# A change to a kernel

A Trainium2 kernel in raw Bass. Each change is traced through the code before it is run; then its result is given, and at the end why.

## The inputs

The reference program's inputs, by name, type and shape:

~~~text
x: float32 [6250, 256]
src: int32 [106250]
dst: int32 [106250]
edge_attr_64: float32 [106250, 64]
L0_gnn_W: float32 [256, 512]
L0_gnn_b: float32 [256]
L1_gnn_W: float32 [256, 256]
L1_gnn_W_e: float32 [64, 256]
L1_gnn_att_src: float32 [8, 32]
L1_gnn_att_dst: float32 [8, 32]
L1_gnn_att_edge: float32 [8, 32]
L1_gnn_bias: float32 [256]
L1_gnn_gamma: float32 [256]
L1_gnn_beta: float32 [256]
~~~

## The kernel

This version passes the check below. Parts that the changes do not touch are left out, as marked.

~~~python
import concourse.bass as bass
from concourse import mybir
from contextlib import ExitStack
P = 128
N, D, E, EDIM = 6250, 256, 106250, 64
HEADS = 8
C = D // HEADS
GROUP = 16
GROUPS = -(-E // (P * GROUP))
TILES = GROUP * GROUPS
BLOCKS = -(-N // P)
CHUNKS = 7
ROWS = CHUNKS * P
ACC = BLOCKS * P + P
XROW = D + HEADS
WIDE = XROW + HEADS
FULL, LEFT = E // P, E % P
BIG = 1.0e30
LN_EPS = 1.0e-5
fp32 = mybir.dt.float32
i32 = mybir.dt.int32
ALU = mybir.AluOpType
ACT = mybir.ActivationFunctionType
AX = mybir.AxisListType
ENGINE = mybir.EngineType
def wait(engine, semaphore, value):
    if isinstance(value, int) and value <= 0:
        return
    engine.wait_ge(semaphore, value)
class Order:
    def __init__(self, engine, semaphore, start):
        self.engine, self.semaphore, self.start, self.steps = engine, semaphore, start, 0
    def did(self, instruction):
        instruction.then_inc(self.semaphore, 1)
        self.steps += 1
    def settle(self):
        wait(self.engine, self.semaphore, self.start + self.steps)
def cols(start, size):
    return bass.ds(start, size) if not isinstance(start, int) else slice(start, start + size)
def tile_bases(nc, base_row, engine, first_tile):
    _, values = nc.values_load_multi_w_load_instructions(
        base_row[0:1, cols(first_tile, GROUP)], engines=(engine,), min_val=0, max_val=N,
        skip_runtime_bounds_check_because="they are node numbers, at most N for the padding")
    return values
def gnn_kernel(nc, x, src, dst, edge_attr, w0, b0, w1, w_e, att_src, att_dst, att_edge, bias, gamma, beta, out):
    ctx = ExitStack()
    with ctx:
        def sb(name, shape, dt=fp32):
            return ctx.enter_context(nc.sbuf_tensor(name, shape, dt))
        def sem(name):
            return ctx.enter_context(nc.semaphore(name))
        z_dram = nc.dram_tensor("z_dram", (BLOCKS * P, D), fp32).ap()
        x1_dram = nc.dram_tensor("x1_dram", (BLOCKS * P, D), fp32).ap()
        xp_dram = nc.dram_tensor("xp_dram", (BLOCKS * P, XROW), fp32).ap()
        adst_dram = nc.dram_tensor("adst_dram", (ACC, HEADS), fp32).ap()
        cut_dram = nc.dram_tensor("cut_dram", (ROWS * P,), fp32)
        PS = [ctx.enter_context(nc.psum_tensor(f"bank{i}", [P, 512], fp32)) for i in range(8)]
        acc = sb("acc", [P, 3, ACC])
        srcT = sb("srcT", [P, ROWS], i32)
        relT = sb("relT", [P, ROWS])
        base_row = sb("base_row", [1, ROWS], i32)
        a_edge = sb("a_edge", [P, TILES * HEADS])
        ident = sb("ident", [P, P])
        iota = sb("iota", [P, P])
        head_of = sb("head_of", [P, HEADS])
        tile_of = sb("tile_of", [P, GROUP])
        head_row = sb("head_row", [HEADS, P])
        spread = sb("spread", [P, 3, P])
        region = sb("region", [P, 4 * GROUP * XROW])
        taken = [0]
        def carve(*shape):
            size = 1
            for n in shape:
                size *= n
            v = region[:, taken[0]:taken[0] + size]
            taken[0] += size
            if len(shape) == 2:
                v = v.rearrange("p (a b) -> p a b", a=shape[0])
            if len(shape) == 3:
                v = v.rearrange("p (a b c) -> p a b c", a=shape[0], b=shape[1])
            return v
# ... lines 82 to 85 left out
        v_edge = carve(2 * HEADS)
        ones = carve(P)
        rdeg = carve(BLOCKS)
        contB = carve(ROWS)
        shared = taken[0]
        dcur = carve(CHUNKS, P)
        dprev = carve(CHUNKS, P)
        srcf = carve(CHUNKS, P)
        diff = carve(CHUNKS, P)
        cut = carve(CHUNKS, P)
        rel = carve(CHUNKS, P)
        cont = carve(CHUNKS)
        w0_in = carve(2, 2 * D)
        w1_in = carve(2, D)
        we_in = carve(D)
        att_b = carve(3, D)
        prod = carve(3, D)
        d_i = sb("d_i", [P, 3, CHUNKS * P], i32) if False else None
        ints = region[:, taken[0]:taken[0] + 3 * ROWS].bitcast(i32).rearrange("p (a c e) -> p a c e", a=3, c=CHUNKS)
        taken[0] += 3 * ROWS
        assert taken[0] <= 4 * GROUP * XROW, taken[0]
        with ExitStack() as phase:
            blank = phase.enter_context(nc.semaphore("index_blank"))
            loaded = phase.enter_context(nc.semaphore("index_loaded"))
            weights = phase.enter_context(nc.semaphore("weights_loaded"))
            made = phase.enter_context(nc.semaphore("constants_made"))
            cast = phase.enter_context(nc.semaphore("vector_steps"))
            turned = phase.enter_context(nc.semaphore("indices_turned"))
            wturned = phase.enter_context(nc.semaphore("weights_turned"))
            stored = phase.enter_context(nc.semaphore("cuts_stored"))
            maskt = phase.enter_context(nc.semaphore("masks_turned"))
            block = phase.enter_context(nc.Block())
            SRC, CUR, PREV = range(3)
            CASTS, WEIGHTS_READY = 6, 0
            @block.gpsimd
            def _(pool):
                nc.gpsimd.memset(ints[:, SRC, :, :], 0)
                nc.gpsimd.memset(ints[:, CUR, :, :], N)
                nc.gpsimd.memset(ints[:, PREV, :, :], N).then_inc(blank, 1)
                pool.wait_ge(blank, 1)
                nc.gpsimd.memset(ints[0:1, PREV, 0, 0:1], -1).then_inc(blank, 1)
                nc.gpsimd.memset(ones, 1.0)
                nc.gpsimd.memset(v_edge, 0.0)
                nc.gpsimd.iota(iota[:, :], [[1, P]], base=0, channel_multiplier=0,
                               allow_small_or_imprecise_dtypes=True)
                nc.gpsimd.memset(ident[:, :], 0.0).then_inc(made, 1)
                pool.wait_ge(made, 1)
                nc.gpsimd.affine_select(out=ident[:, :], in_=ident[:, :], compare_op=ALU.not_equal, fill=1.0,
                                        base=0, pattern=[[-1, P]], channel_multiplier=1).then_inc(made, 1)
                nc.gpsimd.memset(acc[:, :, :], 0.0).then_inc(made, 1)
            @block.sync
            def _(sp):
                sp.wait_ge(blank, 2)
                whole = 6 * P * P
                rest = FULL - 6 * P
                def rows(first, n):
                    return n * P
                for which, array in ((SRC, src), (CUR, dst)):
                    sp.dma_start(ints[:, which, 0:6, :], array[0:whole].rearrange("(c t e) -> t c e", c=6, e=P)).then_inc(loaded, 16)
                    sp.dma_start(ints[0:rest, which, 6, :], array[whole:FULL * P].rearrange("(t e) -> t e", e=P)).then_inc(loaded, 16)
                    sp.dma_start(ints[rest:rest + 1, which, 6, 0:LEFT], array[FULL * P:E].rearrange("(t e) -> t e", t=1)).then_inc(loaded, 16)
                sp.dma_start(ints[0:1, PREV, 0, 1:P], dst[0:P - 1].rearrange("(t e) -> t e", t=1)).then_inc(loaded, 16)
                sp.dma_start(ints[1:P, PREV, 0, :], dst[P - 1:P - 1 + (P - 1) * P].rearrange("(t e) -> t e", e=P)).then_inc(loaded, 16)
                sp.dma_start(ints[:, PREV, 1:6, :], dst[P * P - 1:whole - 1].rearrange("(c t e) -> t c e", c=5, e=P)).then_inc(loaded, 16)
                sp.dma_start(ints[0:rest, PREV, 6, :], dst[whole - 1:FULL * P - 1].rearrange("(t e) -> t e", e=P)).then_inc(loaded, 16)
                sp.dma_start(ints[rest:rest + 1, PREV, 6, 0:LEFT + 1], dst[FULL * P - 1:E].rearrange("(t e) -> t e", t=1)).then_inc(loaded, 16)
                sp.wait_ge(cast, CASTS)
                sp.dma_start(cut_dram.ap().rearrange("(c t e) -> t c e", c=CHUNKS, e=P), cut).then_inc(stored, 16)
                sp.wait_ge(stored, 16)
            @block.scalar
            def _(act):
                act.dma_start(w0_in, w0.rearrange("(k p) i -> p k i", p=P)).then_inc(weights, 16)
                act.dma_start(w1_in, w1.rearrange("(k p) o -> p k o", p=P)).then_inc(weights, 16)
                act.dma_start(we_in[0:EDIM, :], w_e[:, :]).then_inc(weights, 16)
                act.dma_start(we_in[EDIM:2 * EDIM, :], w_e[:, :]).then_inc(weights, 16)
                for n, att in enumerate((att_src, att_dst, att_edge)):
                    act.dma_start(att_b[:, n, :], att.rearrange("h c -> (h c)").partition_broadcast(P)).then_inc(weights, 16)
                act.dma_start(b0_all, b0.partition_broadcast(P)).then_inc(weights, 16)
                act.wait_ge(turned, 1)
                for n in range(2):
                    width = 4 * P if n == 0 else 3 * P
                    nc.scalar.copy(relT[:, 4 * P * n:4 * P * n + width], PS[n][:, 0:width])
                    nc.scalar.copy(srcT[:, 4 * P * n:4 * P * n + width], PS[2 + n][:, 0:width])
                    nc.scalar.copy(contB[:, 4 * P * n:4 * P * n + width], PS[4 + n][:, 0:width])
                    nc.scalar.copy(base_row[0:1, 4 * P * n:4 * P * n + width], PS[6 + n][0:1, 0:width])
                act.drain().then_inc(maskt, 1)
                act.wait_ge(wturned, 1)
                nc.scalar.copy(w_self[:, :, :].rearrange("p a b -> p (a b)"), PS[0][:, :])
                nc.scalar.copy(w_agg[:, :, :].rearrange("p a b -> p (a b)"), PS[1][:, :])
                nc.scalar.copy(head_row[:, :], PS[2][0:HEADS, 0:P])
            @block.vector
            def _(dve):
                order = Order(dve, cast, 0)
                dve.wait_ge(loaded, 16 * 11)
                order.did(nc.vector.tensor_copy(srcf, ints[:, SRC, :, :]))
                order.did(nc.vector.tensor_copy(dcur, ints[:, CUR, :, :]))
                order.did(nc.vector.tensor_copy(dprev, ints[:, PREV, :, :]))
                order.settle()
                order.did(nc.vector.tensor_tensor(rel, dcur, dcur[:, :, 0:1].to_broadcast([P, CHUNKS, P]), ALU.subtract))
                order.did(nc.vector.tensor_tensor(diff, dcur, dprev, ALU.subtract))
                order.settle()
                order.did(nc.vector.tensor_scalar(cut, diff, -BIG, None, ALU.mult))
                assert order.steps == CASTS
                order.did(nc.vector.tensor_scalar(cont, diff[:, :, 0], -1.0, 1.0, ALU.mult, ALU.add))
                dve.wait_ge(made, 2)
                th = ident[:, :].rearrange("p (t h) -> p t h", h=HEADS)
                order.did(nc.vector.tensor_reduce(head_of[:, :], th.rearrange("p t h -> p h t"), AX.X, ALU.add))
                order.did(nc.vector.tensor_reduce(tile_of[:, :], th, AX.X, ALU.add))
                order.settle()
                for k in range(2):
                    order.did(nc.vector.tensor_copy(spread[:, k, :].rearrange("p (h c) -> p h c", c=C),
                                                    head_of[:, 4 * k:4 * k + 4].unsqueeze(2).to_broadcast([P, 4, C])))
                order.did(nc.vector.tensor_copy(spread[:, 2, 0:HEADS], head_of[:, :]))
                order.did(nc.vector.memset(spread[:, 2, HEADS:P], 0.0))
                dve.wait_ge(weights, 16 * 8)
                for n in range(2):
                    order.did(nc.vector.tensor_copy(w_wide[:, :, 0:D], w1_in) if n == 0 else
                              nc.vector.tensor_tensor(prod[:, 2, :], we_in, att_b[:, 2, :], ALU.mult))
                for n in range(2):
                    for k in range(2):
                        order.settle()
                        order.did(nc.vector.tensor_tensor(prod[:, k, :], w1_in[:, k, :], att_b[:, n, :], ALU.mult))
                        order.settle()
                        order.did(nc.vector.tensor_reduce(w_wide[:, k, D + HEADS * n:D + HEADS * (n + 1)],
                                                          prod[:, k, :].rearrange("p (h c) -> p h c", c=C), AX.X, ALU.add))
                for n in range(2):
                    half = slice(EDIM * n, EDIM * (n + 1))
                    order.did(nc.vector.tensor_reduce(v_edge[half, HEADS * n:HEADS * (n + 1)],
                                                      prod[half, 2, :].rearrange("p (h c) -> p h c", c=C), AX.X, ALU.add))
                order.settle()
            @block.tensor
            def _(pe):
                pe.wait_ge(made, 2)
                pe.wait_ge(cast, CASTS + 1)
                for c in range(CHUNKS):
                    at = slice(P * (c % 4), P * (c % 4) + P)
                    nc.tensor.transpose(PS[c // 4][:, at], rel[:, c, :], ident[:, :])
                    nc.tensor.transpose(PS[2 + c // 4][:, at], srcf[:, c, :], ident[:, :])
                    nc.tensor.matmul(PS[4 + c // 4][:, at], cont[:, c:c + 1].to_broadcast([P, P]), ident[:, :], start=True, stop=True)
                    last = nc.tensor.transpose(PS[6 + c // 4][0:1, at], dcur[:, c, 0:1], ident[:, :])
                last.then_inc(turned, 1)
                pe.wait_ge(maskt, 1)
                pe.wait_ge(weights, 16 * 8)
                pe.wait_ge(cast, CASTS + 3)
                for i in range(4):
                    for o in range(2):
                        nc.tensor.transpose(PS[i // 2][:, D * (i % 2) + P * o:D * (i % 2) + P * (o + 1)],
                                            w0_in[:, o, P * i:P * (i + 1)], ident[:, :])
                nc.tensor.transpose(PS[2][0:HEADS, 0:P], head_of[:, :], ident[:, :]).then_inc(wturned, 1)
        taken[0] = shared
        HALF = GROUP // 2
        ring = carve(2, GROUP, D)
        onehot = sb("onehot", [P, 2 * GROUP, P])
        edge_in = carve(2, GROUP * EDIM)
        edgeT = carve(2, 512)
        x_in = carve(2, D)
        xT = carve(2, D)
        z_out = carve(2, D)
        idx = sb("idx", [P, 4, GROUP], i32)
        assert taken[0] <= 4 * GROUP * XROW, taken[0]
        AGG = PS[0:4]
        TE, AE, ZB = PS[4:6], PS[6], PS[7]
        last_rows = N - (BLOCKS - 1) * P
        with ExitStack() as phase:
            def psem(name):
                return phase.enter_context(nc.semaphore(name))
# ... lines 252 to 269 left out
            def pairs(engine, body):
                for u in range(2):
                    body(u, u, 0)
                with engine.Fori(1, 24) as i:
                    for u in range(2):
                        body(2 * i + u, u, i)
                for s in range(48, GROUPS):
                    body(s, s % 2, s // 2)
            def has_block(s):
                return not isinstance(s, int) or s < BLOCKS
            @block.gpsimd
            def _(pool):
                def group(s, u, i):
                    wait(pool, idx_ready, s + 1)
                    for h in range(2):
                        wait(pool, agg_ready, GROUP * (s - 2) + HALF * (h + 1))
                        pool.sem_inc(gate, 1)
                        for t in range(HALF * h, HALF * (h + 1)):
                            nc.gpsimd.indirect_dma_start(
                                out=ring[:, u, t, :], out_offset=None, in_=x[:, :],
                                in_offset=bass.IndirectOffsetOnAxis(ap=idx[:, u, t:t + 1], axis=0),
                            ).then_inc(gathered[u][h], 16)
                pairs(pool, group)
# ... lines 293 to 384 left out
            def _(act):
                def group(s, u, i):
                    bases = tile_bases(nc, base_row, ENGINE.Activation, GROUP * s)
                    for t in range(GROUP):
                        if t == 1 and has_block(s):
                            act.wait_ge(xt_ready, s + 1)
                            wait(act, z_ready, s - 1)
                            nc.scalar.copy(xT[:, u, :], ZB[:, 0:D]).then_inc(xt_copied, 1)
                        act.wait_ge(agg_ready, GROUP * s + t + 1)
                        wait(act, acc_copied, GROUP * s + t)
                        act.sem_inc(gate, 1)
                        nc.scalar.copy(acc[:, :, bass.ds(bases[t] + 1, P - 1)],
                                       AGG[t % 4][:, 0:3 * P].rearrange("p (a b) -> p a b", a=3)[:, :, 1:P]).then_inc(acc_copied, 1)
                pairs(act, group)
            @block.vector
            def _(dve):
                def build_onehot(unit_tiles, rel_cols, h):
                    nc.vector.tensor_tensor(onehot[:, HALF * h:HALF * (h + 1), :],
                                            iota[:, :].unsqueeze(1).to_broadcast([P, HALF, P]),
                                            rel_cols.unsqueeze(2).to_broadcast([P, HALF, P]), ALU.is_equal).then_inc(onehot_ready, 1)
                def group(s, u, i):
                    bases = tile_bases(nc, base_row, ENGINE.DVE, GROUP * s)
                    for t in range(GROUP):
# ... lines 408 to 412 left out
                        if t == 2 and (not isinstance(s, int) or s + 2 < GROUPS):
                            dve.wait_ge(gathered[u][1], 16 * HALF * (i + 1))
                            nc.vector.tensor_copy(idx[:, u, :], srcT[:, cols(GROUP * s + 2 * GROUP, GROUP)]).then_inc(idx_ready, 1)
                        if t == 1 or t == 5:
                            bank = t // 4
# ... lines 418 to 422 left out
                        if t == 11 and has_block(s):
                            dve.wait_ge(z_ready, s + 1)
                            wait(dve, z_stored[u], 16 * i)
                            nc.vector.tensor_tensor(z_out[:, u, :], ZB[:, D:2 * D], x_in[:, u, :], ALU.add).then_inc(zsum, 1)
                            dve.wait_ge(zsum, s + 1)
                            nc.vector.tensor_tensor(z_out[:, u, :], z_out[:, u, :], b0_all, ALU.add).then_inc(z_summed, 1)
                        if t == 14:
                            dve.wait_ge(ae_ready, s + 1)
                            nc.vector.tensor_copy(a_edge[:, cols(P * s, P)], AE[:, 0:P]).then_inc(ae_copied, 1)
                        dve.wait_ge(acc_copied, GROUP * s + t + 1)
                        wait(dve, agg_free, GROUP * s + t)
                        col = acc[:, :, bass.ds(bases[t], 1)].rearrange("p a o -> p (a o)")
                        nc.vector.scalar_tensor_tensor(
                            out=col, in0=col, scalar=contB[:, cols(GROUP * s + t, 1)],
                            in1=AGG[t % 4][:, 0:3 * P].rearrange("p (a b) -> p a b", a=3)[:, :, 0],
                            op0=ALU.mult, op1=ALU.add).then_inc(agg_free, 1)
                nc.vector.memset(x_in[:, :, :], 0.0).then_inc(xblank, 1)
                for s in range(2):
                    nc.vector.tensor_copy(idx[:, s, :], srcT[:, GROUP * s:GROUP * (s + 1)]).then_inc(idx_ready, 1)
                build_onehot(None, relT[:, 0:HALF], 0)
                pairs(dve, group)
        taken[0] = shared
        z_in, staged, y_mid, x1_new, x1T = carve(2, D), carve(2, D), carve(2, D), carve(2, D), carve(2, D)
        x_wide = carve(2, WIDE)
        stats, moments, spreads = carve(2, 6), carve(2, 2), carve(2, 4)
        DEG = PS[6]
        def skewed(engine, body, depth):
            for j in range(4):
                body(j, j % 2, lambda lag, j=j: (j - lag) // 2)
            with engine.Fori(2, 24) as i:
                for u in range(2):
                    body(2 * i + u, u, lambda lag, u=u: i + (u - lag) // 2)
            for j in range(48, BLOCKS + depth):
                body(j, j % 2, lambda lag, j=j: (j - lag) // 2)
        def inside(b):
            return not isinstance(b, int) or 0 <= b < BLOCKS
        with ExitStack() as phase:
            def psem(name):
                return phase.enter_context(nc.semaphore(name))
# ... lines 462 to 473 left out
            def _(sp):
                def step(j, u, half):
                    if inside(j):
                        wait(sp, y_made, j - 1)
                        sp.dma_start(z_in[:, u, :], z_dram[cols(j * P, P), :]).then_inc(z_loaded[u], 16)
                    if inside(j - 1):
                        sp.wait_ge(x1_ready, j)
                        sp.dma_start(x1_dram[cols((j - 1) * P, P), :], x1_new[:, 1 - u, :]).then_inc(x1_stored[1 - u], 16)
                    if inside(j - 2):
                        sp.wait_ge(wide_copied, j - 1)
                        sp.dma_start(xp_dram[cols((j - 2) * P, P), :], x_wide[:, u, 0:XROW]).then_inc(wide_stored[u], 16)
                        sp.dma_start(adst_dram[cols((j - 2) * P, P), :], x_wide[:, u, XROW:WIDE]).then_inc(wide_stored[u], 16)
                skewed(sp, step, 2)
                for p in range(2):
                    sp.wait_ge(x1_stored[p], 16 * (25 - p))
                    sp.wait_ge(wide_stored[p], 32 * (25 - p))
            @block.tensor
            def _(pe):
                for b in range(BLOCKS):
                    last = nc.tensor.matmul(DEG[:, b:b + 1], acc[0:1, 2, P * b:P * (b + 1)], ones[0:1, 0:1], start=True, stop=True)
                last.then_inc(deg_ready, 1)
                def step(j, u, half):
                    if inside(j):
                        pe.wait_ge(staged_ready, j + 1)
                        wait(pe, y_made, j - 1)
                        for k in range(2):
                            last = nc.tensor.matmul(PS[u][:, 0:D], staged[:, u, P * k:P * (k + 1)], w_agg[:, k, :],
                                                    start=(k == 0), stop=(k == 1))
                        last.then_inc(self_ready, 1)
                    if inside(j - 1):
                        pe.wait_ge(x1_ready, j)
                        wait(pe, x1t_copied, j - 2)
                        for k in range(2):
                            last = nc.tensor.transpose(PS[3 - u][:, P * k:P * (k + 1)], x1_new[:, 1 - u, P * k:P * (k + 1)], ident[:, :])
                        last.then_inc(x1t_ready, 1)
                    if inside(j - 2):
                        pe.wait_ge(x1t_copied, j - 1)
                        wait(pe, wide_copied, j - 3)
                        for k in range(2):
                            last = nc.tensor.matmul(PS[4 + u][:, 0:WIDE], x1T[:, u, P * k:P * (k + 1)], w_wide[:, k, :],
                                                    start=(k == 0), stop=(k == 1))
                        last.then_inc(wide_ready, 1)
                skewed(pe, step, 2)
            @block.scalar
            def _(act):
                def step(j, u, half):
                    if inside(j):
                        wait(act, self_ready, j - 1)
                        act.sem_inc(gate, 1)
                        nc.scalar.copy(staged[:, u, :].rearrange("p (k n) -> p k n", k=2),
                                       acc[:, 0:2, cols(j * P, P)]).then_inc(staged_ready, 1)
                    if inside(j - 1):
                        act.wait_ge(x1t_ready, j)
                        wait(act, wide_ready, j - 2)
                        nc.scalar.copy(x1T[:, 1 - u, :], PS[3 - u][:, 0:D]).then_inc(x1t_copied, 1)
                    if inside(j):
                        act.wait_ge(var_ready, j + 1)
                        nc.scalar.activation(spreads[:, u, 1:2], spreads[:, u, 0:1], ACT.Sqrt).then_inc(sd_ready, 1)
                skewed(act, step, 2)
            @block.vector
            def _(dve):
                dve.wait_ge(deg_ready, 1)
                nc.vector.tensor_scalar(rdeg, DEG[:, 0:BLOCKS], 1.0, None, ALU.max).then_inc(rdeg_steps, 1)
                dve.wait_ge(rdeg_steps, 1)
                nc.vector.reciprocal(rdeg, rdeg).then_inc(rdeg_steps, 1)
                dve.wait_ge(rdeg_steps, 2)
                def step(j, u, half):
                    if inside(j - 1):
                        v = 1 - u
                        dve.wait_ge(sd_ready, j)
                        nc.vector.reciprocal(spreads[:, v, 2:3], spreads[:, v, 1:2]).then_inc(rsd_made, 1)
                        dve.wait_ge(rsd_made, j)
                        wait(dve, x1_stored[v], 16 * half(1))
                        nc.vector.tensor_scalar(x1_new[:, v, :], y_mid[:, v, :], moments[:, v, 0:1], spreads[:, v, 2:3],
                                                ALU.subtract, ALU.mult).then_inc(x1_ready, 1)
                    if inside(j):
                        dve.wait_ge(self_ready, j + 1)
                        dve.wait_ge(z_loaded[u], 16 * (half(0) + 1))
                        nc.vector.scalar_tensor_tensor(out=y_mid[:, u, :], in0=PS[u][:, 0:D], scalar=rdeg[:, cols(j, 1)],
                                                       in1=z_in[:, u, :], op0=ALU.mult, op1=ALU.add).then_inc(y_made, 1)
                        dve.wait_ge(y_made, j + 1)
                        nc.vector.bn_stats(stats[:, u, :], y_mid[:, u, :]).then_inc(stats_made, 1)
                        dve.wait_ge(stats_made, j + 1)
                        dve.sem_inc(gate, 1)
                        nc.vector.bn_aggr(moments[:, u, :], stats[:, u, :]).then_inc(moments_made, 1)
                        dve.wait_ge(moments_made, j + 1)
                        nc.vector.tensor_scalar(spreads[:, u, 0:1], moments[:, u, 1:2], LN_EPS, None, ALU.add).then_inc(var_ready, 1)
                    if inside(j - 2):
                        dve.wait_ge(wide_ready, j - 1)
                        wait(dve, wide_stored[u], 32 * half(2))
                        nc.vector.tensor_copy(x_wide[:, u, :], PS[4 + u][:, 0:WIDE]).then_inc(wide_copied, 1)
                skewed(dve, step, 2)
        SLOTS = 4
# ... lines 567 to 583 left out
        AGG, TR, LOOK, VT, MS = PS[0:4], PS[4], PS[5], PS[6], PS[7]
        NSTEP = 13
        with ExitStack() as phase:
            def psem(name):
                return phase.enter_context(nc.semaphore(name))
# ... lines 589 to 592 left out
            hot_ready = psem("hot_ready")
# ... lines 594 to 613 left out
            def more(s, ahead=1):
                return not isinstance(s, int) or s + ahead < GROUPS
# ... lines 616 to 618 left out
            def _(pool):
                def group(s, u, i):
                    pool.wait_ge(idx_ready, s + 1)
                    wait(pool, agg_ready, GROUP * (s - 3))
                    pool.sem_inc(gate, 1)
                    for t in range(GROUP):
                        nc.gpsimd.indirect_dma_start(
                            out=rows[:, u, t, :], out_offset=None, in_=xp_dram[:, :],
                            in_offset=bass.IndirectOffsetOnAxis(ap=idx[:, u, t:t + 1], axis=0),
                        ).then_inc(gathered[u], 16)
                fours(pool, group)
            @block.sync
            def _(sp):
                def fetch(q, p):
                    bases = tile_bases(nc, base_row, ENGINE.SP, GROUP * q)
                    wait(sp, below_ready, q - 1)
                    for t in range(GROUP):
                        sp.dma_start(windows[:, p, t, :], adst_dram[bass.ds(bases[t], P), :]).then_inc(fetched[p], 16)
                    sp.dma_start(cuts[:, p, :], bass.AP(tensor=cut_dram, offset=q * (GROUP * P),
                                                        ap=[[P, GROUP], [0, HEADS], [1, P + 1]])).then_inc(fetched[p], 16)
                def group(s, u, i):
                    if more(s):
                        fetch(s + 1, (u + 1) % 2)
                fetch(0, 0)
                fours(sp, group)
            FETCHES = 16 * (GROUP + 1)
# ... lines 645 to 706 left out
            def _(act):
                def front(q, k):
                    if k in (2, 4, 6, 8):
                        g = k // 2 - 1
                        act.wait_ge(tr_ready, 4 * q + g + 1)
                        wait(act, looked_up, 4 * q + g - 1)
                        nc.scalar.copy(hotT[:, g % 2, :], TR[:, :]).then_inc(tr_copied, 1)
                    if k == 14:
                        act.wait_ge(below_ready, q + 1)
                        nc.scalar.activation(powers[:, :], below[:, :], ACT.Exp).then_inc(powers_ready, 1)
                def group(s, u, i):
                    bases = tile_bases(nc, base_row, ENGINE.Activation, GROUP * s)
                    for t in range(GROUP):
                        if more(s):
                            front(s + 1, t)
                        act.wait_ge(agg_ready, GROUP * s + t + 1)
                        wait(act, acc_copied, GROUP * s + t)
                        act.sem_inc(gate, 1)
                        nc.scalar.copy(acc[:, :, bass.ds(bases[t] + 1, P - 1)],
                                       AGG[t % 4][:, 0:3 * P].rearrange("p (a b) -> p a b", a=3)[:, :, 1:P]).then_inc(acc_copied, 1)
                for k in range(GROUP):
                    front(0, k)
                fours(act, group)
            @block.vector
            def _(dve):
# ... lines 732 to 789 left out
                def weigh(s, u, p, g):
                    v = rows[:, u, 4 * g:4 * (g + 1), 0:D].rearrange("p t (h c) -> p t h c", c=C)
                    w = weight[:, p, 4 * HEADS * g:4 * HEADS * (g + 1)].rearrange("p (t h) -> p t h", h=HEADS)
                    nc.vector.tensor_tensor(v, v, w.unsqueeze(3).to_broadcast([P, 4, HEADS, C]), ALU.mult).then_inc(weighted, 1)
                def group(s, u, i):
                    p = u % 2
# ... lines 796 to 800 left out
                    if more(s, 4):
                        nc.vector.tensor_copy(idx[:, u, :], srcT[:, cols(GROUP * s + 4 * GROUP, GROUP)]).then_inc(idx_ready, 1)
                    weigh(s, u, p, 1)
                    for t in range(GROUP):
# ... lines 805 to 812 left out
                        wait(dve, agg_free, GROUP * s + t)
                        nc.vector.tensor_tensor(col, col, fac, ALU.mult).then_inc(scaled, 1)
                        dve.wait_ge(acc_copied, GROUP * s + t + 1)
                        dve.wait_ge(scaled, GROUP * s + t + 1)
                        nc.vector.tensor_tensor(col, col, now, ALU.add).then_inc(agg_free, 1)
                    if more(s):
                        assert order.steps == NSTEP, order.steps
                nc.vector.memset(running[:, 0:1], -BIG).then_inc(steps, 1)
                dve.wait_ge(steps, 1)
                for r in range(4):
                    nc.vector.tensor_copy(idx[:, r, :], srcT[:, GROUP * r:GROUP * (r + 1)]).then_inc(idx_ready, 1)
                order = Order(dve, steps, 1)
                for k in range(GROUP):
                    front(0, 0, 0, k, order, FETCHES, 16 * GROUP)
                assert order.steps == NSTEP
                fours(dve, group)
        taken[0] = 0
        x1_in, staged3 = carve(2, D), carve(2, 3 * P)
        x1_bias, x1_beta, y1, t1, g1, y2, result = (carve(2, D) for _ in range(7))
        bias_all, gamma_all, beta_all = carve(D), carve(D), carve(D)
        stats, moments, spreads = carve(2, 6), carve(2, 2), carve(2, 4)
        stats2, moments2, spreads2 = carve(2, 6), carve(2, 2), carve(2, 4)
        rden = carve(2, HEADS)
        with ExitStack() as phase:
            def psem(name):
                return phase.enter_context(nc.semaphore(name))
            vectors = psem("vectors_loaded")
            x1_loaded = [psem(f"x1_loaded{p}") for p in range(2)]
            staged_ready, sums_turned = psem("sums_staged"), psem("sums_turned")
            x1_added = psem("x1_added")
# ... lines 843 to 852 left out
            def _(sp):
                for v, a in ((bias_all, bias), (gamma_all, gamma), (beta_all, beta)):
                    sp.dma_start(v, a.partition_broadcast(P)).then_inc(vectors, 16)
                def step(j, u, half):
                    if inside(j):
                        wait(sp, x1_added, j - 1)
                        sp.dma_start(x1_in[:, u, :], x1_dram[cols(j * P, P), :]).then_inc(x1_loaded[u], 16)
                    if inside(j - 3):
                        sp.wait_ge(result_made, j - 2)
                        n = last_rows if isinstance(j, int) and j - 3 == BLOCKS - 1 else P
                        sp.dma_start(out[cols((j - 3) * P, n), :], result[0:n, 1 - u, :]).then_inc(stored[1 - u], 16)
                skewed(sp, step, 3)
                for p in range(2):
                    sp.wait_ge(stored[p], 16 * (25 - p))
            @block.gpsimd
            def _(pool):
                pool.wait_ge(vectors, 48)
                def step(j, u, half):
                    if inside(j):
                        pool.wait_ge(x1_loaded[u], 16 * (half(0) + 1))
                        wait(pool, y2_made, j - 1)
                        nc.gpsimd.tensor_tensor(x1_bias[:, u, :], x1_in[:, u, :], bias_all, ALU.add)
                        nc.gpsimd.tensor_tensor(x1_beta[:, u, :], x1_in[:, u, :], beta_all, ALU.add).then_inc(x1_added, 1)
                    if inside(j - 1):
                        pool.wait_ge(t1_made, j)
                        wait(pool, y2_made, j - 2)
                        nc.gpsimd.tensor_tensor(g1[:, 1 - u, :], t1[:, 1 - u, :], gamma_all, ALU.mult).then_inc(g1_made, 1)
                skewed(pool, step, 3)
            @block.tensor
            def _(pe):
                def step(j, u, half):
                    if inside(j):
                        pe.wait_ge(staged_ready, j + 1)
                        wait(pe, y1_made, j - 1)
                        for k in range(3):
                            last = nc.tensor.transpose(PS[u][:, P * k:P * (k + 1)], staged3[:, u, P * k:P * (k + 1)], ident[:, :])
                        last.then_inc(sums_turned, 1)
                skewed(pe, step, 3)
            @block.scalar
            def _(act):
                def step(j, u, half):
                    if inside(j):
                        wait(act, sums_turned, j - 1)
                        act.sem_inc(gate, 1)
                        nc.scalar.copy(staged3[:, u, :].rearrange("p (k n) -> p k n", k=3),
                                       acc[:, :, cols(j * P, P)]).then_inc(staged_ready, 1)
                    if inside(j):
                        act.wait_ge(var1_ready, j + 1)
                        nc.scalar.activation(spreads[:, u, 1:2], spreads[:, u, 0:1], ACT.Sqrt).then_inc(sd1_ready, 1)
                    if inside(j - 2):
                        act.wait_ge(var2_ready, j - 1)
                        nc.scalar.activation(spreads2[:, u, 1:2], spreads2[:, u, 0:1], ACT.Sqrt).then_inc(sd2_ready, 1)
                skewed(act, step, 3)
# ... lines 906 to 953 left out
_INS = ['x', 'src', 'dst', 'edge_attr_64', 'L0_gnn_W', 'L0_gnn_b', 'L1_gnn_W', 'L1_gnn_W_e', 'L1_gnn_att_src', 'L1_gnn_att_dst',
        'L1_gnn_att_edge', 'L1_gnn_bias', 'L1_gnn_gamma', 'L1_gnn_beta']
def kernel(**inputs):
# ... lines 957 to 962 left out
    for name in _INS:
        a = _np.ascontiguousarray(inputs[name])
        arrays[f"in_{name}"] = a
        args.append(nc.dram_tensor(f"in_{name}", a.shape, _mybir.dt.from_np(a.dtype), kind="ExternalInput").ap())
    args.append(nc.dram_tensor("out_0", (N, D), _mybir.dt.float32, kind="ExternalOutput").ap())
# ... lines 968 to 971 left out
~~~

## The check

Each version is built for the chip and then run in the instruction-level simulator with its race detector on. The run must end, and the outputs must be finite and agree with the reference within bounds. A version can fail by a data race, a semaphore race, a deadlock, NaN or inf, wrong values, a read of memory that it has not written, or a refusal by the build. The simulator fills memory that was never written with NaN and refuses most reads of bytes that still belong to an earlier tile. The race detector takes semaphore waits and drains, with what follows from them, as order. Queue order serves between TensorE's matmuls and transposes, except in the row-tile case below; on another engine it does not order a compute instruction's write after an earlier compute instruction's read, whatever the distance. It also counts as data races, when nothing orders them, two engines on one PSUM bank and 32-partition quadrant, reads included; two matmuls from different row tiles of one tiling mode into one bank and quadrant; and two Pool instructions in which different Q7 cores both read or both write the same 16 partitions, the cores being counted from each operand's start partition. A wait on an engine's compute instruction covers its earlier compute instructions. Most reads of SBUF or PSUM bytes last written under another tensor's name are refused, padding included.

## Change 1, to the kernel above

~~~diff
--- before.py
+++ after.py
@@ -53,12 +53,14 @@
         x1_dram = nc.dram_tensor("x1_dram", (BLOCKS * P, D), fp32).ap()
         xp_dram = nc.dram_tensor("xp_dram", (BLOCKS * P, XROW), fp32).ap()
         adst_dram = nc.dram_tensor("adst_dram", (ACC, HEADS), fp32).ap()
+        max_dram = nc.dram_tensor("max_dram", (ACC, HEADS), fp32).ap()
         cut_dram = nc.dram_tensor("cut_dram", (ROWS * P,), fp32)
         PS = [ctx.enter_context(nc.psum_tensor(f"bank{i}", [P, 512], fp32)) for i in range(8)]
         acc = sb("acc", [P, 3, ACC])
         srcT = sb("srcT", [P, ROWS], i32)
         relT = sb("relT", [P, ROWS])
         base_row = sb("base_row", [1, ROWS], i32)
+        flag = sb("flag", [1, 1], i32)
         a_edge = sb("a_edge", [P, TILES * HEADS])
         ident = sb("ident", [P, P])
         iota = sb("iota", [P, P])
@@ -95,6 +97,8 @@
         cut = carve(CHUNKS, P)
         rel = carve(CHUNKS, P)
         cont = carve(CHUNKS)
+        jumps = carve(CHUNKS, P)
+        jumped, jumps_all = carve(1), carve(1)
         w0_in = carve(2, 2 * D)
         w1_in = carve(2, D)
         we_in = carve(D)
@@ -113,6 +117,7 @@
             turned = phase.enter_context(nc.semaphore("indices_turned"))
             wturned = phase.enter_context(nc.semaphore("weights_turned"))
             stored = phase.enter_context(nc.semaphore("cuts_stored"))
+            flagged = phase.enter_context(nc.semaphore("jumps_summed"))
             maskt = phase.enter_context(nc.semaphore("masks_turned"))
             block = phase.enter_context(nc.Block())
             SRC, CUR, PREV = range(3)
@@ -187,6 +192,9 @@
                 order.did(nc.vector.tensor_scalar(cut, diff, -BIG, None, ALU.mult))
                 assert order.steps == CASTS
                 order.did(nc.vector.tensor_scalar(cont, diff[:, :, 0], -1.0, 1.0, ALU.mult, ALU.add))
+                order.did(nc.vector.scalar_tensor_tensor(out=jumps, in0=diff, scalar=-1.0, in1=diff, op0=ALU.add, op1=ALU.mult))
+                order.settle()
+                order.did(nc.vector.tensor_reduce(jumped, jumps.rearrange("p c e -> p (c e)"), AX.X, ALU.add))
                 dve.wait_ge(made, 2)
                 th = ident[:, :].rearrange("p (t h) -> p t h", h=HEADS)
                 order.did(nc.vector.tensor_reduce(head_of[:, :], th.rearrange("p t h -> p h t"), AX.X, ALU.add))
@@ -212,6 +220,11 @@
                     half = slice(EDIM * n, EDIM * (n + 1))
                     order.did(nc.vector.tensor_reduce(v_edge[half, HEADS * n:HEADS * (n + 1)],
                                                       prod[half, 2, :].rearrange("p (h c) -> p h c", c=C), AX.X, ALU.add))
+                dve.wait_ge(flagged, 1)
+                order.did(nc.vector.tensor_scalar(jumps_all[0:1, :], PS[7][0:1, 0:1], 1.0, None,
+                                                  ALU.min))
+                order.settle()
+                order.did(nc.vector.tensor_copy(flag[:, :], jumps_all[0:1, :]))
                 order.settle()
             @block.tensor
             def _(pe):
@@ -225,6 +238,8 @@
                     last = nc.tensor.transpose(PS[6 + c // 4][0:1, at], dcur[:, c, 0:1], ident[:, :])
                 last.then_inc(turned, 1)
                 pe.wait_ge(maskt, 1)
+                pe.wait_ge(cast, CASTS + 3)
+                nc.tensor.matmul(PS[7][0:1, 0:1], jumped, ones[:, 0:1], start=True, stop=True).then_inc(flagged, 1)
                 pe.wait_ge(weights, 16 * 8)
                 pe.wait_ge(cast, CASTS + 3)
                 for i in range(4):
@@ -441,6 +456,104 @@
                     nc.vector.tensor_copy(idx[:, s, :], srcT[:, GROUP * s:GROUP * (s + 1)]).then_inc(idx_ready, 1)
                 build_onehot(None, relT[:, 0:HALF], 0)
                 pairs(dve, group)
+        SPAN = 400
+        SPANS = ACC // SPAN
+        assert SPANS * SPAN == ACC
+        BASES = 4 * P
+        class General:
+            def __init__(self, phase, name, carve):
+                def psem(what):
+                    return phase.enter_context(nc.semaphore(f"{name}_{what}"))
+                self.nodes, self.hot, self.row = carve(ACC), carve(ACC), carve(XROW)
+                spare = onehot[:, :, :].rearrange("p t n -> p (t n)")
+                self.bases_f, self.dst_of, self.unit = spare[0:1, 0:ROWS], spare[:, ROWS:2 * ROWS], spare[:, 2 * ROWS:2 * ROWS + P]
+                self.spare = spare[:, 2 * ROWS + P:]
+                self.iota_ready, self.bases_ready, self.bases_spread = psem("nodes_ready"), psem("bases_ready"), psem("bases_spread")
+                self.prepared = psem("prepared")
+                self.indexed, self.loaded = psem("tile_indexed"), psem("tile_loaded")
+                self.hot_ready, self.summed, self.added = psem("hot_ready"), psem("tile_summed"), psem("sums_added")
+                self.steps = psem("vector_steps")
+                self.gates = {what: psem(f"{what}_gate") for what in ("pool", "vector")}
+            def number_nodes(self):
+                nc.gpsimd.iota(self.nodes, [[1, ACC]], base=0, channel_multiplier=0,
+                               allow_small_or_imprecise_dtypes=True).then_inc(self.iota_ready, 1)
+            def spread_bases(self, pe):
+                pe.wait_ge(self.bases_ready, 1)
+                for n in range(0, ROWS, BASES):
+                    width = min(BASES, ROWS - n)
+                    last = nc.tensor.matmul(PS[n // BASES][:, 0:width], self.unit[0:1, 0:P], self.bases_f[:, n:n + width],
+                                            start=True, stop=True)
+                last.then_inc(self.bases_spread, 1)
+            def prepare(self, dve):
+                nc.vector.memset(acc[:, :, :], 0.0)
+                nc.vector.memset(self.unit, 1.0)
+                nc.vector.tensor_copy(self.bases_f, base_row[0:1, :]).then_inc(self.bases_ready, 1)
+                dve.wait_ge(self.bases_spread, 1)
+                for n in range(0, ROWS, BASES):
+                    width = min(BASES, ROWS - n)
+                    nc.vector.tensor_tensor(self.dst_of[:, n:n + width], relT[:, n:n + width], PS[n // BASES][:, 0:width],
+                                            ALU.add).then_inc(self.prepared, 1)
+                dve.wait_ge(self.prepared, 2)
+                dve.sem_inc(self.added, 2)
+                dve.wait_ge(self.iota_ready, 1)
+            def index_tile(self, dve, t):
+                dve.sem_inc(self.gates["vector"], 1)
+                nc.vector.tensor_copy(idx[:, 0, 0:1], srcT[:, cols(t, 1)])
+                nc.vector.tensor_copy(idx[:, 0, 1:2], self.dst_of[:, cols(t, 1)]).then_inc(self.indexed, 1)
+            def gather(self, pool, target, table, which, semaphore):
+                pool.sem_inc(self.gates["pool"], 1)
+                nc.gpsimd.indirect_dma_start(
+                    out=target, out_offset=None, in_=table,
+                    in_offset=bass.IndirectOffsetOnAxis(ap=idx[:, 0, which:which + 1], axis=0)).then_inc(semaphore, 16)
+            def mark_nodes(self, dve, t):
+                nc.vector.tensor_scalar(self.hot, self.nodes, self.dst_of[:, cols(t, 1)], None, ALU.is_equal).then_inc(self.hot_ready, 1)
+            def sum_tile(self, pe, t, counts):
+                pe.wait_ge(self.hot_ready, t + 1)
+                for c in range(SPANS):
+                    pe.wait_ge(self.added, SPANS * t + c + 1)
+                    hot = self.hot[:, SPAN * c:SPAN * (c + 1)]
+                    banks = PS[3 * (c % 2):3 * (c % 2) + 3]
+                    for k in range(2):
+                        nc.tensor.matmul(banks[k][:, 0:SPAN], self.row[:, P * k:P * (k + 1)], hot, start=True, stop=True)
+                    nc.tensor.matmul(banks[2][0:HEADS, 0:SPAN], counts, hot, start=True, stop=True).then_inc(self.summed, 1)
+            def add_tile(self, dve, t):
+                dve.wait_ge(self.added, SPANS * t + 2)
+                for c in range(SPANS):
+                    dve.wait_ge(self.summed, SPANS * t + c + 1)
+                    at = slice(SPAN * c, SPAN * (c + 1))
+                    banks = PS[3 * (c % 2):3 * (c % 2) + 3]
+                    for k in range(2):
+                        nc.vector.tensor_tensor(acc[:, k, at], acc[:, k, at], banks[k][:, 0:SPAN], ALU.add)
+                    nc.vector.tensor_tensor(acc[0:HEADS, 2, at], acc[0:HEADS, 2, at], banks[2][0:HEADS, 0:SPAN],
+                                            ALU.add).then_inc(self.added, 1)
+        def is_general(engine):
+            return engine.value_load(flag[0:1, 0:1], min_val=0, max_val=1)
+        taken[0] = shared
+        with ExitStack() as phase:
+            g = General(phase, "general0", carve)
+            block = phase.enter_context(nc.Block())
+            @block.gpsimd
+            def _(pool):
+                with pool.If(is_general(pool) != 0):
+                    g.number_nodes()
+                    with pool.Fori(0, TILES) as t:
+                        pool.wait_ge(g.indexed, t + 1)
+                        g.gather(pool, g.row[:, 0:D], x[:, :], 0, g.loaded)
+            @block.tensor
+            def _(pe):
+                with pe.If(is_general(pe) != 0):
+                    g.spread_bases(pe)
+                    with pe.Fori(0, TILES) as t:
+                        pe.wait_ge(g.loaded, 16 * t + 16)
+                        g.sum_tile(pe, t, g.unit[:, 0:HEADS])
+            @block.vector
+            def _(dve):
+                with dve.If(is_general(dve) != 0):
+                    g.prepare(dve)
+                    with dve.Fori(0, TILES) as t:
+                        g.index_tile(dve, t)
+                        g.mark_nodes(dve, t)
+                        g.add_tile(dve, t)
         taken[0] = shared
         z_in, staged, y_mid, x1_new, x1T = carve(2, D), carve(2, D), carve(2, D), carve(2, D), carve(2, D)
         x_wide = carve(2, WIDE)
@@ -827,6 +940,111 @@
                 assert order.steps == NSTEP
                 fours(dve, group)
         taken[0] = 0
+        with ExitStack() as phase:
+            g = General(phase, "general1", carve)
+            at_dst, mixed, best, m_new, m_old = (carve(HEADS) for _ in range(5))
+            found = carve(HEADS + 1)
+            diagonal = carve(HEADS + 1, P)
+            masked = carve(HEADS, P)
+            unlike = carve(P)
+            lowest = carve(ACC // P * HEADS)
+            exps = carve(HEADS)
+            def psem(name):
+                return phase.enter_context(nc.semaphore(name))
+            logits_made, rows_spread = psem("general1_logits_made"), psem("general1_rows_spread")
+            table_blank, table_stored = psem("general1_lowest_made"), psem("general1_table_stored")
+            maxima_loaded, maxima_made, maxima_stored = psem("general1_maxima_loaded"), psem("general1_maxima_made"), psem("general1_maxima_stored")
+            below_made, exps_made, weighed = psem("general1_below_made"), psem("general1_exps_made"), psem("general1_weighed")
+            steps = g.steps
+            block = phase.enter_context(nc.Block())
+            @block.gpsimd
+            def _(pool):
+                with pool.If(is_general(pool) != 0):
+                    g.number_nodes()
+                    pool.wait_ge(table_blank, 1)
+                    pool.dma_start(max_dram[:, :].rearrange("(p k) h -> p (k h)", p=P), lowest).then_inc(table_stored, 16)
+                    pool.wait_ge(table_stored, 16)
+                    with pool.Fori(0, TILES) as t:
+                        pool.wait_ge(g.indexed, t + 1)
+                        g.gather(pool, g.row, xp_dram[:, :], 0, g.loaded)
+                        g.gather(pool, at_dst, adst_dram[:, :], 1, g.loaded)
+                        g.gather(pool, m_old, max_dram[:, :], 1, maxima_loaded)
+                        pool.wait_ge(maxima_made, t + 1)
+                        pool.sem_inc(g.gates["pool"], 1)
+                        nc.gpsimd.indirect_dma_start(
+                            out=max_dram[:, :], out_offset=bass.IndirectOffsetOnAxis(ap=idx[:, 0, 1:2], axis=0),
+                            in_=m_new, in_offset=None).then_inc(maxima_stored, 16)
+                        pool.wait_ge(maxima_stored, 16 * t + 16)
+                    with pool.Fori(0, TILES) as t:
+                        pool.wait_ge(g.indexed, t + (TILES + 1))
+                        g.gather(pool, g.row, xp_dram[:, :], 0, g.loaded)
+                        g.gather(pool, m_old, max_dram[:, :], 1, maxima_loaded)
+            @block.tensor
+            def _(pe):
+                with pe.If(is_general(pe) != 0):
+                    g.spread_bases(pe)
+                    with pe.Fori(0, TILES) as t:
+                        pe.wait_ge(logits_made, t + 1)
+                        for n in range(2):
+                            nc.tensor.matmul(PS[n][:, :], g.unit, diagonal[:, 4 * n:4 * n + 4, :].rearrange("p h e -> p (h e)"),
+                                             start=True, stop=True)
+                        nc.tensor.matmul(PS[2][:, 0:P], g.unit, diagonal[:, HEADS, :], start=True, stop=True).then_inc(rows_spread, 1)
+                    with pe.Fori(0, TILES) as t:
+                        pe.wait_ge(weighed, t + 1)
+                        g.sum_tile(pe, t, exps)
+            @block.scalar
+            def _(act):
+                with act.If(is_general(act) != 0):
+                    with act.Fori(0, TILES) as t:
+                        act.wait_ge(below_made, t + 1)
+                        nc.scalar.activation(exps, mixed, ACT.Exp).then_inc(exps_made, 1)
+            @block.vector
+            def _(dve):
+                with dve.If(is_general(dve) != 0):
+                    nc.vector.memset(lowest, -BIG).then_inc(table_blank, 1)
+                    g.prepare(dve)
+                    with dve.Fori(0, TILES) as t:
+                        order = Order(dve, steps, 7 * t)
+                        g.index_tile(dve, t)
+                        dve.wait_ge(g.loaded, 32 * t + 32)
+                        mine = a_edge[:, cols(HEADS * t, HEADS)]
+                        order.did(nc.vector.tensor_tensor(mixed, at_dst, mine, ALU.add))
+                        order.settle()
+                        order.did(nc.vector.tensor_tensor(mixed, mixed, g.row[:, D:XROW], ALU.add))
+                        order.settle()
+                        order.did(nc.vector.scalar_tensor_tensor(out=found[:, 0:HEADS], in0=mixed, scalar=0.2, in1=mixed,
+                                                                 op0=ALU.mult, op1=ALU.max))
+                        order.did(nc.vector.tensor_copy(found[:, HEADS:HEADS + 1], g.dst_of[:, cols(t, 1)]))
+                        order.settle()
+                        dve.sem_inc(g.gates["vector"], 1)
+                        nc.vector.tensor_copy(mine, found[:, 0:HEADS])
+                        nc.vector.tensor_tensor(diagonal, ident[:, :].unsqueeze(1).to_broadcast([P, HEADS + 1, P]),
+                                                found.unsqueeze(2).to_broadcast([P, HEADS + 1, P]), ALU.mult).then_inc(logits_made, 1)
+                        dve.wait_ge(rows_spread, t + 1)
+                        order.did(nc.vector.tensor_scalar(unlike, PS[2][:, 0:P], found[:, HEADS:HEADS + 1], -BIG, ALU.not_equal, ALU.mult))
+                        order.settle()
+                        for n in range(2):
+                            last = nc.vector.tensor_tensor(masked[:, 4 * n:4 * n + 4, :], PS[n][:, :].rearrange("p (h e) -> p h e", h=4),
+                                                           unlike.unsqueeze(1).to_broadcast([P, 4, P]), ALU.add)
+                        order.did(last)
+                        order.settle()
+                        order.did(nc.vector.tensor_reduce(best, masked, AX.X, ALU.max))
+                        order.settle()
+                        dve.wait_ge(maxima_loaded, 16 * t + 16)
+                        nc.vector.tensor_tensor(m_new, best, m_old, ALU.max).then_inc(maxima_made, 1)
+                        dve.wait_ge(maxima_stored, 16 * t + 16)
+                        assert order.steps == 7
+                    with dve.Fori(0, TILES) as t:
+                        g.index_tile(dve, t)
+                        dve.wait_ge(maxima_loaded, 16 * t + 16 * (TILES + 1))
+                        nc.vector.tensor_tensor(mixed, a_edge[:, cols(HEADS * t, HEADS)], m_old, ALU.subtract).then_inc(below_made, 1)
+                        g.mark_nodes(dve, t)
+                        dve.wait_ge(exps_made, t + 1)
+                        dve.wait_ge(g.loaded, 16 * t + (32 * TILES + 16))
+                        heads = g.row[:, 0:D].rearrange("p (h c) -> p h c", c=C)
+                        nc.vector.tensor_tensor(heads, heads, exps.unsqueeze(2).to_broadcast([P, HEADS, C]), ALU.mult).then_inc(weighed, 1)
+                        g.add_tile(dve, t)
+        taken[0] = 0
         x1_in, staged3 = carve(2, D), carve(2, 3 * P)
         x1_bias, x1_beta, y1, t1, g1, y2, result = (carve(2, D) for _ in range(7))
         bias_all, gamma_all, beta_all = carve(D), carve(D), carve(D)
~~~

### Trace

1. Hunks in order.
 - DRAM `max_dram` (6400 x 8) and SBUF `flag` [1,1] i32 are added.
 - Region carves `jumps` (7 x 128), `jumped` and `jumps_all` are added.
 - Semaphore `flagged` is added.
 - Vector, first block: two `order.did` instructions on `cast` go in after `cont`. They read `diff` and write `jumps` and `jumped`.
 - Vector, end of first block: a wait on `flagged`, a read of PS[7][0:1,0:1], then writes of `jumps_all` and `flag`.
 - Tensor, first block: a wait on `cast` and a 128x1 by 128x1 matmul into PS[7], incrementing `flagged`.
 - Class `General` and a block `general0` under `If(flag != 0)` are added. They use `acc`, `onehot`, `idx`, PS[0:6] and region carves.
 - Block `general1` is added under the same condition, with `max_dram`, `diagonal`, `masked` and others.

2. Space in the region. It holds 4 * 16 * 264 = 16896 floats. The first phase gains 896 + 2 = 898. The carves of lines 82 to 85 are left out. The printed ones after them are 16+128+49+896 shared, 6*896+7, 898, 1024+512+256+768+768 and 2688, which sum to 13386. That leaves 3510 for the unseen persistent weights, whose used shapes (`w_self` and `w_agg` 512 each, `w_wide` 2*272, `b0_all` 256) come to 1824. The total is 15210, and it fits. `general0` takes 1824+1089+12800+264 = 15977. `general1` starts at 0: 13064+40+9+1152+1024+128+400+8 = 15825. `onehot` has 4096 columns, and 2*896+128 = 1920 are used. `flag` adds almost nothing outside the region. Space closes.

3. Are `jumps` and `jumped` ordered on Vector? The `diff` write is followed by `order.settle()` before `cut`, so `jumps` reads finished data. Then comes `order.settle()` and the reduce over `jumps`. For sorted destinations with every node present, differences are 0 or 1, so (d-1)*d is 0. The first edge has predecessor -1, and the padding has N in both, apart from the last real edge, where N - 6249 = 1. The arithmetic holds.

4. Count the `cast` steps, since the tensor block waits on exact numbers. `srcf` is 1, `dcur` 2, `dprev` 3, `rel` 4, `diff` 5, `cut` 6. The line `assert order.steps == CASTS` is met at 6. Then `cont` is 7, `jumps` 8, `jumped` 9. After them `head_of` is 10 and `tile_of` is 11. Before the change `head_of` was 8 and `tile_of` 9.

5. The sync engine waits for `cast` at `CASTS` = 6, which still covers `cut`. The first tensor wait, `CASTS + 1` = 7, still covers `rel`, `srcf`, `cont` and `dcur`. Neither moves.

6. The new matmul: `pe.wait_ge(cast, CASTS + 3)` is 9, so `jumped` is complete. `ones` was set by Pool before the `ident` memset that increments `made`, and the tensor engine waited for `made` at 2. PS[7] was read by ScalarE for `base_row`. The `act.drain().then_inc(maskt, 1)` and `pe.wait_ge(maskt, 1)` put that read before this write. The output is one partition and one column with `start=True`. This instruction closes.

7. The next tensor lines are `pe.wait_ge(weights, 16 * 8)` and `pe.wait_ge(cast, CASTS + 3)`, again 9. Then the `w0_in` transposes run, and then `nc.tensor.transpose(PS[2][0:HEADS, 0:P], head_of[:, :], ident[:, :])`. Is the `head_of` write, now step 10, finished by then? The value 9 says only that `jumped` finished. At that moment Vector may still be at `dve.wait_ge(made, 2)` or inside the `head_of` reduce. So the `cast` wait no longer covers it.

8. Could another edge supply the order? `weights` is incremented only by ScalarE-issued DMAs, none of which waits for Vector. `maskt` follows `turned`, which follows `cast` at 7. `made` comes from Pool alone. `flagged` goes from the tensor engine to Vector, and Vector waits for it long after `head_of`. In the other direction, Vector passes no wait between `jumped` and `head_of` that depends on the transpose. The tensor read of `head_of` and the Vector write of it therefore have no path in either direction. The Trainium skill's overview page says that engines run in parallel and synchronize only through semaphores, so program position in the two blocks gives nothing. This is unordered access to the same SBUF bytes.

9. Is the read reached on every input? It stands in the first block, under no `If`, before `flag` even exists. The transposes of `w0_in` that precede it use up time, as does the DMA wait. Thus the values are likely right in practice, yet the detector counts only waits and drains.

10. The end of the first Vector block: `dve.wait_ge(flagged, 1)` precedes the PS[7] read, `jumps_all` is settled, and `flag` gets an integer 0 or 1. During this read the tensor engine writes PS[0], PS[1] and PS[2], and ScalarE reads those same three, so bank 7 is not shared. Both operands are legal for Vector. The later `value_load` of `flag` comes in another block.

11. The general blocks, briefly. 16 spans of 400 make 6400. In `sum_tile` with t=0, c=0 the tensor engine waits for `added` at 1, given by `sem_inc(self.added, 2)`; for c=2 it waits for 3, which is the add of span 0 in the same three banks. A middle tile, t=416, c=0 waits for 6657 against 2+6656 when all earlier spans are added. The last tile, t=831, c=15, waits for 13312, within 2+13296+14. `hot` is rewritten only after the last `summed` of the previous tile, awaited in `add_tile`. In `general1` each tile makes seven steps, matching `7 * t`. Nothing there comes earlier than step 8.

12. Weighing. The space, the new matmul, the flag read and the span counters close. One fault stands, and it lies in old code whose constant was left behind: two increments were inserted ahead of `head_of`, while the transpose still waits for `CASTS + 3`. The missing edge exists on every schedule and every input, in the first block. For the transpose to read bytes of `head_of` not yet written, the tensor engine would actually have to overtake Vector, which is less likely. The forecast is a data race on `head_of`.

Verdict before the run: it fails with a data race (chance of passing: 4 in 100).

### Result

The version failed with a data race.

~~~text
RaceCondition: Single-core race (core 0)
READ(head_of) without proper synchronization with prior op WRITE(head_of) which is DVE instruction #10, but this READ is only synchronized with DVE instructions through #9.
Prior Instruction I-123 : DVE TensorReduce wait:S[constants_made]>=2 out=[dt.float32@head_of_set:[[8, 128], [1, 8]]] in=[dt.float32@ident_set:[[128, 128], [1, 8], [8, 16]]] op=AluOpType.add axis=AxisListType.X  update:S[vector_steps]++1
Current Instruction I-201 :  PE Matmult out=[dt.float32@bank2_set:[[512, 8], [1, 128]]] in=[dt.float32@ident_set:[[128, 128], [1, 128]], dt.float32@head_of_set:[[8, 128], [1, 8]]] start_tensor_calc=True stop_tensor_calc=True is_transpose=True tile_size=(128, 32) tile_position=(0, 0)  update:S[weights_turned]++1
~~~

## Trying a fix

Step 7 of the trace found this fault. The message's DVE instruction #10 is the `head_of` reduce on `cast` (`vector_steps`), and "through #9" is `CASTS + 3`, which now names `jumped`. The later wait must reach `CASTS + 5`, again covering `head_of` and `tile_of`.

~~~diff
--- before.py
+++ after.py
@@ -242,5 +242,5 @@
                 nc.tensor.matmul(PS[7][0:1, 0:1], jumped, ones[:, 0:1], start=True, stop=True).then_inc(flagged, 1)
                 pe.wait_ge(weights, 16 * 8)
-                pe.wait_ge(cast, CASTS + 3)
+                pe.wait_ge(cast, CASTS + 5)
                 for i in range(4):
                     for o in range(2):
~~~

A count of 11 covers `head_of` at 10 and `tile_of` at 11. Vector reaches both after only `made` at 2 and its own settles, before it waits for `weights` or `flagged`, so no cycle of waits arises. The wait at 9 before the `jumped` matmul stays right, as do the waits at 6 and 7. The remaining risk is a second fault in the new conditional blocks, which this race may have hidden. Chance of passing: 87 in 100.

The patched version passed the check.

The run confirms that the patch cures the race without a deadlock; the patched version was not run on a chip. "must reach `CASTS + 5`" is false: `CASTS + 4` covers the transpose's read of `head_of`. The extra step waits for `tile_of`, as the original wait did. "after only `made` at 2" omits `dve.wait_ge(loaded, 16 * 11)`, which adds no cycle.

## Why change 1 failed

The deciding rule comes from the message and the code: a wait covers only the increments that it counts and what is ordered before them. Before the change the same constant meant that `tile_of` was finished, and with it the earlier `head_of`. The Trainium skill's architecture overview calls unsynchronized access to the same memory a real hazard.

On a chip the transpose could therefore read stale bytes, though the intervening waits and transposes make this unlikely; not run.

The trace in hindsight. The forecast was right, by the true cause. Steps 4, 7 and 8 decided it: the recount, the wait left behind, and the search that excluded every other edge.

Step 3 is false in "apart from the last real edge, where N - 6249 = 1". That difference belongs to the first padding entry: `LEFT` is 10, `PREV` is loaded over `0:LEFT + 1`, and at index 10 `CUR` holds N while `PREV` holds the last destination. The product is still 0.

Step 2 rested on left-out lines 82 to 85 for the persistent carves. The pass of the patched version settles that the space fits and that the checked run meets no fault in the rest of the change. It does not show whether the `If` bodies ran.

To carry over. When counted increments are inserted ahead of a producer, renumber every later step of that semaphore and check each consumer's wait constant against its producer's new number, including an old wait that the diff leaves untouched.
